# Per-head query square sums in the attention block: full-width stationary operands read from a flat, padded split buffer

A Trainium2 kernel in raw Bass, reviewed for correctness before it was run.

## The reference

~~~python
import numpy as np
import jax
import jax.numpy as jnp
def _softmax(x, axis=-1):
    return jax.nn.softmax(x, axis=axis)
def _gelu(x):
    return jax.nn.gelu(x, approximate=True)
def _silu(x):
    return jax.nn.silu(x)
def _sigmoid(x):
    return jax.nn.sigmoid(x)
def _layernorm(x, axis=-1, eps=1e-05):
    m = jnp.mean(x, axis=axis, keepdims=True)
    v = jnp.var(x, axis=axis, keepdims=True)
    return (x - m) / jnp.sqrt(v + eps)
def _scatter_add(tgt, idx, src, axis=0):
    return tgt.at[idx].add(src)
def _segment_sum(src, seg, n):
    return jax.ops.segment_sum(src, seg, n)
kernel_name = 'mk_flamingo_gated_d1_seqx_r4_8085e8'
def setup_inputs(seed: int=0):
    np.random.seed(seed)
    _w = jnp.asarray
    def _rec_inputs():
        import jax
        import jax.numpy as jnp
        _rk = jax.random.key(seed)
        x = -0.0003929 + 0.9999 * jax.random.normal(jax.random.fold_in(_rk, 1), (32, 100, 512), jnp.float32)
        _lenS = 100 - jax.random.randint(jax.random.fold_in(_rk, 7), (32,), 0, max(1, 100 // 4) + 1, jnp.int32)
        _lenS2 = 361 - jax.random.randint(jax.random.fold_in(_rk, 8), (32,), 0, max(1, 361 // 4) + 1, jnp.int32)
        _ctx_1024P = jax.random.normal(jax.random.fold_in(_rk, 11), (32, 16, 256), jnp.float32)
        _ctx_1024c = jax.random.dirichlet(jax.random.fold_in(_rk, 511), 0.3 * jnp.ones((16,), jnp.float32), (32, 361))
        _ctx_1024t = jnp.einsum('bsk,bkd->bsd', _ctx_1024c, _ctx_1024P)
        _ctx_1024t = _ctx_1024t * jax.lax.rsqrt(jnp.mean(jnp.square(_ctx_1024t)) + 1e-12) * 0.953939
        ctx_1024 = 0.000227908 + 0.99994 * (_ctx_1024t + 0.3 * jax.random.normal(jax.random.fold_in(_rk, 611), (32, 361, 256), jnp.float32))
        _g = jax.random.normal(jax.random.fold_in(_rk, 9001), (2, 1), jnp.float32)
        _g = jnp.sign(_g) * jnp.maximum(jnp.abs(_g), 1.0) + (_g == 0) * 1.0
        g_xattn = _g[0]
        g_ffn = _g[1]
        return (x, ctx_1024, g_xattn, g_ffn)
    x, ctx_1024, g_xattn, g_ffn = _rec_inputs()
    def _L0_xattn_setup():
        import jax, jax.numpy as jnp
        import numpy as np
        EPS = 1e-05
        def rmsnorm(x, g, eps=EPS):
            var = jnp.mean(jnp.square(x), axis=-1, keepdims=True)
            return x * jax.lax.rsqrt(var + eps) * g
        key = jax.random.key(seed)
        ks = jax.random.split(key, 8)
        B, Sq, Skv = (2, 1024, 128)
        dim, cdim, H, D = (512, 256, 16, 128)
        inner = H * D
        s = lambda f: 1.0 / np.sqrt(f)
        return {'hidden_states': jax.random.normal(ks[0], (B, Sq, dim), jnp.float32), 'encoder_hidden_states': jax.random.normal(ks[1], (B, Skv, cdim), jnp.float32), 'Wq': jax.random.normal(ks[2], (dim, inner), jnp.float32) * s(dim), 'Wk': jax.random.normal(ks[3], (cdim, inner), jnp.float32) * s(cdim), 'Wv': jax.random.normal(ks[4], (cdim, inner), jnp.float32) * s(cdim), 'Wo': jax.random.normal(ks[5], (inner, dim), jnp.float32) * s(inner), 'gq': jnp.ones((D,), jnp.float32), 'gk': jnp.ones((D,), jnp.float32)}
    _L0_xattn_all = _L0_xattn_setup()
    _L0_xattn_in = {k: v for k, v in _L0_xattn_all.items() if k in ('Wq', 'Wk', 'Wv', 'Wo', 'gq', 'gk')}
    del _L0_xattn_all
    def _L0_ffn_setup():
        import jax, jax.numpy as jnp
        import numpy as np
        EPS = 1e-05
        def _weight_quant(w):
            scale = jnp.clip(jnp.mean(jnp.abs(w)), EPS, None)
            wq = jnp.clip(jnp.round(w / scale), -1.0, 1.0) * scale
            return w + jax.lax.stop_gradient(wq - w)
        def _act_quant(x):
            scale = 127.0 / jnp.clip(jnp.max(jnp.abs(x), axis=-1, keepdims=True), EPS, None)
            xq = jnp.clip(jnp.round(x * scale), -128.0, 127.0) / scale
            return x + jax.lax.stop_gradient(xq - x)
        def _bitlinear(x, w):
            return jnp.einsum('...i,oi->...o', _act_quant(x), _weight_quant(w))
        key = jax.random.key(seed)
        k1, k2, k3, k4 = jax.random.split(key, 4)
        d_model, d_ffn = (512, 2048)
        B, S = (4, 512)
        x = jax.random.normal(k1, (B, S, d_model), dtype=jnp.float32)
        w_gate = jax.random.normal(k2, (d_ffn, d_model), dtype=jnp.float32) * d_model ** (-0.5)
        w_up = jax.random.normal(k3, (d_ffn, d_model), dtype=jnp.float32) * d_model ** (-0.5)
        w_down = jax.random.normal(k4, (d_model, d_ffn), dtype=jnp.float32) * d_ffn ** (-0.5)
        return {'x': x, 'w_gate': w_gate, 'w_up': w_up, 'w_down': w_down}
    _L0_ffn_all = _L0_ffn_setup()
    _L0_ffn_in = {k: v for k, v in _L0_ffn_all.items() if k in ('w_gate', 'w_up', 'w_down')}
    del _L0_ffn_all
    return {'x': x, 'ctx_1024': ctx_1024, 'g_xattn': g_xattn, 'g_ffn': g_ffn, 'L0_xattn_Wq': _L0_xattn_in['Wq'], 'L0_xattn_Wk': _L0_xattn_in['Wk'], 'L0_xattn_Wv': _L0_xattn_in['Wv'], 'L0_xattn_Wo': _L0_xattn_in['Wo'], 'L0_xattn_gq': _L0_xattn_in['gq'], 'L0_xattn_gk': _L0_xattn_in['gk'], 'L0_ffn_w_gate': _L0_ffn_in['w_gate'], 'L0_ffn_w_up': _L0_ffn_in['w_up'], 'L0_ffn_w_down': _L0_ffn_in['w_down']}
def reference(x, ctx_1024, g_xattn, g_ffn, L0_xattn_Wq, L0_xattn_Wk, L0_xattn_Wv, L0_xattn_Wo, L0_xattn_gq, L0_xattn_gk, L0_ffn_w_gate, L0_ffn_w_up, L0_ffn_w_down):
    import jax
    import jax.numpy as jnp
    def _L0_xattn_ref(hidden_states, encoder_hidden_states, Wq, Wk, Wv, Wo, gq, gk):
        import jax, jax.numpy as jnp
        import numpy as np
        EPS = 1e-05
        def rmsnorm(x, g, eps=EPS):
            var = jnp.mean(jnp.square(x), axis=-1, keepdims=True)
            return x * jax.lax.rsqrt(var + eps) * g
        B, Sq, _ = hidden_states.shape
        Skv = encoder_hidden_states.shape[1]
        D = gq.shape[0]
        H = Wq.shape[1] // D
        scale = 1.0 / np.sqrt(D)
        q = (hidden_states @ Wq).reshape(B, Sq, H, D)
        k = (encoder_hidden_states @ Wk).reshape(B, Skv, H, D)
        v = (encoder_hidden_states @ Wv).reshape(B, Skv, H, D)
        q = rmsnorm(q, gq)
        k = rmsnorm(k, gk)
        scores = jnp.einsum('bqhd,bkhd->bhqk', q, k) * scale
        attn = jax.nn.softmax(scores, axis=-1)
        out = jnp.einsum('bhqk,bkhd->bqhd', attn, v)
        out = out.reshape(B, Sq, H * D)
        return out @ Wo
    def _L0_ffn_ref(x, w_gate, w_up, w_down):
        import jax, jax.numpy as jnp
        import numpy as np
        EPS = 1e-05
        def _weight_quant(w):
            scale = jnp.clip(jnp.mean(jnp.abs(w)), EPS, None)
            wq = jnp.clip(jnp.round(w / scale), -1.0, 1.0) * scale
            return w + jax.lax.stop_gradient(wq - w)
        def _act_quant(x):
            scale = 127.0 / jnp.clip(jnp.max(jnp.abs(x), axis=-1, keepdims=True), EPS, None)
            xq = jnp.clip(jnp.round(x * scale), -128.0, 127.0) / scale
            return x + jax.lax.stop_gradient(xq - x)
        def _bitlinear(x, w):
            return jnp.einsum('...i,oi->...o', _act_quant(x), _weight_quant(w))
        gate = _bitlinear(x, w_gate)
        up = _bitlinear(x, w_up)
        return _bitlinear(jax.nn.silu(gate) * up, w_down)
    x = x + jnp.tanh(g_xattn[0]) * _L0_xattn_ref(_layernorm(x, axis=-1), ctx_1024, L0_xattn_Wq, L0_xattn_Wk, L0_xattn_Wv, L0_xattn_Wo, L0_xattn_gq, L0_xattn_gk)
    x = x + jnp.tanh(g_ffn[0]) * _L0_ffn_ref(_layernorm(x, axis=-1), L0_ffn_w_gate, L0_ffn_w_up, L0_ffn_w_down)
    return x
_drawn_inputs = setup_inputs
def setup_inputs(seed=0):
    import zlib
    import numpy as np
    out = dict(_drawn_inputs(seed))
    spreads = {'L0_xattn_gq': (1.0, 0.2), 'L0_xattn_gk': (1.0, 0.569)}
    factors = {}
    for name, (base, spread) in spreads.items():
        noise = np.random.default_rng([zlib.crc32(name.encode()), seed]).standard_normal(out[name].shape)
        drawn = base * np.exp(spread * noise) if base else spread * noise
        out[name] = jnp.asarray(drawn.astype(out[name].dtype))
    for name, factor in factors.items():
        out[name] = (out[name] * factor).astype(out[name].dtype)
    return out
~~~

## The kernel before

This version passed the check below.

Parts that the change does not touch are left out, as marked.

~~~python
import concourse.bass as bass
from concourse import mybir
from contextlib import ExitStack
F32 = mybir.dt.float32
BF16 = mybir.dt.bfloat16
ALU = mybir.AluOpType
ACT = mybir.ActivationFunctionType
AX_X = mybir.AxisListType.X
EPS = 1e-5
ROUND = 1.5 * 2.0 ** 23
QMAX = 127.0
def started(value):
    return not isinstance(value, int) or value > 0
def product(pe, out, w_hi, w_lo, m_hi, m_lo, first, last):
    pe.matmul(out, w_hi, m_hi, start=first, stop=False)
    pe.matmul(out, w_hi, m_lo, start=False, stop=False)
    return pe.matmul(out, w_lo, m_hi, start=False, stop=last)
def attention_block(nc, x, ctx, g_xattn, wq, wk, wv, wo, gq, gk, x1, wk_split, wq_split, w_scale, w_ffn, w_tern):
    B, SQ, DM = x.shape
    _, SK, DC = ctx.shape
    D = gq.shape[0]
    INNER = wq.shape[1]
    H = INNER // D
    P = 128
    PAIRS = B // 2
    QT = 2 * SQ
    G = 4
    NG = H // G
    UNITS = 2 * NG
    CM = DM // P
    CC = DC // P
    KVT = -(-SK // P)
    KV = [min(P, SK - t * P) for t in range(KVT)]
    SKP = SK + SK % 2
    SKF = KVT * P
    SQR = -(-SQ // 16) * 16
    NT = DM // P
    TWO = 2
    QD = G // TWO
    YB = NT // TWO
    PIECE = INNER // 2
    MATRICES, W_COLS = w_ffn.shape[0] // P, w_ffn.shape[1]
    CHUNKS = 16
    CHUNK = W_COLS // CHUNKS
    SUM_PAIR, TERN_PAIR = 1, 8
    assert (TERN_PAIR - SUM_PAIR - 1) * UNITS >= MATRICES * CHUNKS <= (PAIRS - 1 - TERN_PAIR) * UNITS
    ctx_rows = ctx.rearrange("b s d -> (b s) d")
    x_rows = x.rearrange("b s d -> (b s) d")
    def shared_uses(first, last):
        order = []
        if first:
            order += [("x", 0), ("x", 1)]
            for u in (UNITS - 3, UNITS - 1):
                order += [("q", u, k) for k in range(QD)] + [("qss", u)]
            order += [("m", UNITS, 0), ("m", UNITS, 1)]
        for u in [] if first else range(1, UNITS, 2):
            v = u + 1
            if more_queries(u, last):
                order += [("q", u, 0)]
            if more_queries(u, last):
                order += [("q", u, 1)]
# ... lines 62 to 80 left out
    AT_FIRST = {k: n for n, k in enumerate(shared_uses(True, False))}
    AT_LOOP = {k: n for n, k in enumerate(shared_uses(False, False))}
    AT_LAST = {k: n for n, k in enumerate(shared_uses(False, True))}
    USES = len(AT_LOOP)
# ... lines 85 to 107 left out
    with ExitStack() as stack:
        def sb(name, shape, dt):
            return stack.enter_context(nc.sbuf_tensor(name, shape, dt))
        def sem(name):
            return stack.enter_context(nc.semaphore(name))
        wk_hi, wk_lo = wk_split[:, 0, :, :], wk_split[:, 1, :, :]
        wq_hi, wq_lo = wq_split[:, 0, :, :], wq_split[:, 1, :, :]
        wv_hi, wv_lo = sb("wv_hi", [P, CC, INNER], BF16), sb("wv_lo", [P, CC, INNER], BF16)
        wo_hi, wo_lo = sb("wo_hi", [P, H, DM], BF16), sb("wo_lo", [P, H, DM], BF16)
        early = sb("early", [P, 3 * PIECE], F32)
        prob = early[0:SQ, 0:2 * G * SK].rearrange("p (b h s) -> p b h s", b=2, h=G)
        pT = sb("pT", [P, 2, QD, 2, TWO, KVT, SQR], BF16)
        uT = sb("uT", [P, 2, CC, G, QT], BF16)
        uT_hi, uT_lo = uT[:, 0, :, :, :], uT[:, 1, :, :, :]
        lent_p = pT[:, :, :, :, :, :, :].rearrange("p b k a h t q -> p (b k a h t q)").bitcast(F32)
        lent_u = uT[:, :, :, :, :].rearrange("p a c h q -> p (a c h q)").bitcast(F32)
        slots = [early[:, k * PIECE:(k + 1) * PIECE] for k in range(3)]
        slots += [lent_p[:, k * PIECE:(k + 1) * PIECE] for k in range(2)] + [lent_u[:, 0:PIECE]]
        STAGES = len(slots)
        khat, ksq = sb("khat", [P, 2, G * D], F32), sb("ksq", [P, 2, G * D], F32)
        ctx_early = khat[:, :, :].rearrange("p a n -> p (a n)")[:, 0:KVT * DC].rearrange("p (t d) -> p t d", t=KVT)
        ksplit = sb("ksplit", [P, KVT, 2, G * D], BF16)
        kT = sb("kT", [P, 2, 2, G, SKF], BF16)
        ctx_raw = sb("ctx_raw", [P, KVT, DC], F32)
        nat = sb("nat", [P, 2, 2, KVT, 2, DC], BF16)
        ctxT = sb("ctxT", [P, 2, 2, CC, SKF], BF16)
        xin = sb("xin", [SQ, 2, DM], F32)
        xT_hi, xT_lo = sb("xT_hi", [P, CM, QT], BF16), sb("xT_lo", [P, CM, QT], BF16)
        qT_hi, qT_lo = sb("qT_hi", [P, 2, G, QT], BF16), sb("qT_lo", [P, 2, G, QT], BF16)
        qsq, qsq_split = sb("qsq", [P, TWO, QT], F32), sb("qsq_split", [P, 2, G, QT], BF16)
        qsq_hi, qsq_lo = qsq_split[:, 0, :, :], qsq_split[:, 1, :, :]
        psplit = sb("psplit", [SQR, QD, 2, TWO, SKF], BF16)
        oT_hi, oT_lo = sb("oT_hi", [P, G, QT], BF16), sb("oT_lo", [P, G, QT], BF16)
        assert NT == G
        yT = qsq_split[:, :, :, :].rearrange("p a h q -> p (a h q)").bitcast(F32).rearrange("p (m q) -> p m q", m=NT)
        xres = sb("xres", [SQ, 2, DM], F32)
        w_raw, w_out = sb("w_raw", [P, CHUNK], F32), sb("w_out", [P, CHUNK], BF16)
        w_abs, w_part = sb("w_abs", [P, MATRICES, CHUNKS], F32), sb("w_part", [P, MATRICES], F32)
        w_ones, w_inv = early[:, 2 * G * SK:2 * G * SK + P], sb("w_inv", [P, MATRICES], F32)
        ident, ones = sb("ident", [P, P], F32), sb("ones", [P, 2], BF16)
        minus_half, zeros = sb("minus_half", [P, 2 * G], F32), sb("zeros", [P, P], BF16)
        g_row = sb("g_row", [P, 3], F32)
        gqk, gate = sb("gqk", [P, 1], F32), sb("gate", [P, 1], F32)
        ln_st, ln_mv = sb("ln_st", [SQ, 2, 6], F32), sb("ln_mv", [SQ, 2, 2], F32)
        ln_var, ln_rstd = sb("ln_var", [SQ, 2], F32), sb("ln_rstd", [SQ, 2], F32)
        kss, kvar, krs = (sb(n, [P, 2, G], F32) for n in ("kss", "kvar", "krs"))
        qvar, qrs = sb("qvar", [SQ, 2 * G], F32), sb("qrs", [SQ, 2, 2 * G], F32)
        nmax, nbias = sb("nmax", [SQ, 2, G], F32), sb("nbias", [SQ, 2, G], F32)
        den, rden = sb("den", [SQ, 2, G], F32), sb("rden", [SQ, 2, G], F32)
        def bank(name):
            return stack.enter_context(nc.psum_tensor(name, [P, 512], F32))
        keys_ps = [bank(f"keys_ps{n}") for n in range(2)]
        score_ps = [bank(f"score_ps{n}") for n in range(2)]
        shared_ps = [bank(f"shared_ps{n}") for n in range(2)]
        y_ps = [bank(f"y_ps{n}") for n in range(YB)]
        w_in = [sem(f"w_in{n}") for n in range(STAGES)]
        w_hi_done, w_lo_done = sem("w_hi_done"), sem("w_lo_done")
        consts_ready, ident_zero, small_in = sem("consts_ready"), sem("ident_zero"), sem("small_in")
        gqk_ready, gate_ready = sem("gqk_ready"), sem("gate_ready")
        ctx_in = [sem(f"ctx_in{b}") for b in range(2)]
        x_in = [sem(f"x_in{b}") for b in range(2)]
        xres_in = [sem(f"xres_in{b}") for b in range(2)]
        x1_out = [sem(f"x1_out{b}") for b in range(2)]
        nat_hi_done, nat_ready, nat_zero = sem("nat_hi_done"), sem("nat_ready"), sem("nat_zero")
        ctxT_in = [sem(f"ctxT_in{b}") for b in range(2)]
        ln_st_done, ln_mv_done = sem("ln_st_done"), sem("ln_mv_done")
        ln_var_done, ln_rstd_done, xhat_ready = sem("ln_var_done"), sem("ln_rstd_done"), sem("xhat_ready")
        keys_done, ksq_done, kss_done = sem("keys_done"), sem("ksq_done"), sem("kss_done")
        kvar_done, krs_done, khat_done = sem("kvar_done"), sem("krs_done"), sem("khat_done")
        k_hi_done, k_lo_done = sem("k_hi_done"), sem("k_lo_done")
        kT_in = [sem(f"kT_in{b}") for b in range(2)]
        scored, nmax_done, nbias_done = sem("scored"), sem("nmax_done"), sem("nbias_done")
        exp_done, rden_done = sem("exp_done"), sem("rden_done")
        p_hi_done, p_lo_done = sem("p_hi_done"), sem("p_lo_done")
        pT_in = [sem(f"pT_in{b}") for b in range(2)]
        shared_done, shared_free = sem("shared_done"), sem("shared_free")
        xT_hi_done, u_hi_done = sem("xT_hi_done"), sem("u_hi_done")
        q_hi_done, q_sq_done, o_hi_done = sem("q_hi_done"), sem("q_sq_done"), sem("o_hi_done")
        q_sqhi_done, q_sqlo_done = sem("q_sqhi_done"), sem("q_sqlo_done")
        qrs_done, y_done, y_free, p_zero = sem("qrs_done"), sem("y_done"), sem("y_free"), sem("p_zero")
        y_turned, y_added = sem("y_turned"), sem("y_added")
        w_raw_in, w_summed, w_ones_ready, w_part_done, w_total_done = (
            sem(n) for n in ("w_raw_in", "w_summed", "w_ones_ready", "w_part_done", "w_total_done"))
        w_scale_done, w_inv_done, w_scaled, w_clipped, w_rounded, w_tern_out, w_tern_in = (
            sem(n) for n in ("w_scale_done", "w_inv_done", "w_scaled", "w_clipped", "w_rounded", "w_tern_out", "w_tern_in"))
        pieces = []
        for w, hi, lo, n in ((wk, wk_hi, wk_lo, CC), (wq, wq_hi, wq_lo, CM), (wv, wv_hi, wv_lo, CC)):
            for c in range(n):
                for cols in (slice(a, a + PIECE) for a in range(0, INNER, PIECE)):
                    pieces.append((w[c * P:(c + 1) * P, cols], hi[:, c, cols], lo[:, c, cols]))
            if hi is wk_hi:
                WK_PIECES = len(pieces)
            if hi is wq_hi:
                WQ_PIECES = len(pieces)
        wo_heads = wo.rearrange("(h p) n -> p h n", p=P)
        PER = PIECE // DM
        for h in range(0, H, PER):
            pieces.append((wo_heads[:, h:h + PER, :], wo_hi[:, h:h + PER, :], wo_lo[:, h:h + PER, :]))
        def staged(n, like):
            s = slots[n % STAGES]
            return s if len(like.shape) == 2 else s.rearrange("p (h n) -> p h n", h=PER)
        block = stack.enter_context(nc.Block())
        @block.sync
        def _(sp):
# ... lines 212 to 248 left out
            for b in range(2):
                load_x(0, b, xin, x_in)
            for n, (src, hi, lo) in enumerate(pieces):
                if n == STAGES:
                    sp.wait_ge(nat_zero, 1)
                    turn_ctx(0, 0, 0), turn_ctx(0, 1, 0)
                if n >= STAGES:
                    sp.wait_ge(w_lo_done, n - STAGES + 1)
                sp.dma_start(staged(n, hi), src).then_inc(w_in[n % STAGES], 16)
                if n == WQ_PIECES + STAGES - 1:
                    for u in (UNITS, UNITS + 1):
# ... lines 260 to 266 left out
            def chunk_at(n):
                return slice(n // CHUNKS * P, (n // CHUNKS + 1) * P), slice(n % CHUNKS * CHUNK, (n % CHUNKS + 1) * CHUNK)
            def load_chunk(i, u):
                n, m = sum_chunk_of(i, u), tern_chunk_of(i, u)
# ... lines 271 to 285 left out
            def load_ternary(u):
# ... lines 287 to 291 left out
                for m, part, parts in {4: ((0, 0, 4),), 5: ((0, 1, 4),), 6: ((0, 2, 4), (0, 3, 4), (1, 0, 4)),
                                       7: ((1, 1, 4), (1, 2, 4), (1, 3, 4)), 8: ((2, 0, 2), (2, 1, 2))}.get(u, ()):
                    if m == 2 and part == 0:
                        sp.wait_ge(keys_done, tile(PAIRS - 1, UNITS - 1, KVT - 1) + 1)
                    cols = slice(part * (W_COLS // parts), (part + 1) * (W_COLS // parts))
                    dst = gate_up[:, m, cols] if m < 2 else down[:, cols]
                    sp.dma_start(dst, w_tern[m * P:(m + 1) * P, cols]).then_inc(w_tern_in, 16)
# ... lines 299 to 334 left out
        def _(eng):
            pe = nc.tensor
            def shared_bank(i, key):
                n, k = use(i, key)
# ... lines 339 to 341 left out
            def keys(i, u, t):
# ... lines 343 to 346 left out
                if started(n - 1):
                    eng.wait_ge(khat_done, n - 1)
                cols = slice(t * P, t * P + KV[t])
                for c in range(CC):
                    last = product(pe, keys_ps[(u + t) % 2][0:KV[t], :], ctxT[:, b, 0, c, cols], ctxT[:, b, 1, c, cols],
                                   wk_hi[:, c, hg * G * D:(hg + 1) * G * D], wk_lo[:, c, hg * G * D:(hg + 1) * G * D],
                                   c == 0, c == CC - 1)
                last.then_inc(keys_done, 1)
            def scores(i, u, h):
# ... lines 356 to 359 left out
                if started(n - 1):
                    eng.wait_ge(exp_done, n - 1)
                qs = slice(b * SQ, (b + 1) * SQ)
                product(pe, score_ps[h % 2][0:SQ, 0:SK], qT_hi[:, g, h, qs], qT_lo[:, g, h, qs],
                        kT[:, b, 0, h, 0:SK], kT[:, b, 1, h, 0:SK], True, True).then_inc(scored, 1)
            def mixed(i, u, c, par):
                v = u % UNITS
                b, r = v % 2, par if u < UNITS else 1 - par
                ps = shared_bank(i, ("m", u, c))
                if c == 0:
                    eng.wait_ge(nat_ready, ((i + u // UNITS) * 2 + b + 1) * KVT)
                    eng.wait_ge(pT_in[b], probs_turned(i, u))
                for t in range(KVT):
                    cols, rows = slice(c * P, (c + 1) * P), slice(0, KV[t])
                    last = product(pe, ps[:, 0:G * SQ], nat[rows, r, b, t, 0, cols], nat[rows, r, b, t, 1, cols],
                                   pT[rows, b, :, 0, :, t, 0:SQ], pT[rows, b, :, 1, :, t, 0:SQ], t == 0, t == KVT - 1)
                last.then_inc(shared_done, 1)
            def turn_x(i, b):
                ps = shared_bank(i, ("x", b))
                eng.wait_ge(xhat_ready, (i + 1) * 2 + b + 1)
                for c in range(CM):
                    last = pe.transpose(ps[:, c * SQ:(c + 1) * SQ], xin[:, b, c * P:(c + 1) * P], ident[0:SQ, 0:SQ])
                last.then_inc(shared_done, 1)
            def queries(i, u, k):
                hg = (u + 3) // 2
                ps = shared_bank(i, ("q", u, k))
                if hg == NG and k == 0:
                    eng.wait_ge(shared_free, use(i, ("x", 1))[0] + 1)
                for j in range(TWO):
                    h = hg % NG * G + k * TWO + j
                    for c in range(CM):
                        last = product(pe, ps[:, j * QT:(j + 1) * QT], wq_hi[:, c, h * D:(h + 1) * D],
                                       wq_lo[:, c, h * D:(h + 1) * D], xT_hi[:, c, :], xT_lo[:, c, :],
                                       c == 0, c == CM - 1)
                last.then_inc(shared_done, 1)
            def query_squares(i, u):
                ps = shared_bank(i, ("qss", u))
                eng.wait_ge(q_sqlo_done, i * (NG * QD) + ((u + 3) // 2 + 1) * QD)
                for b in range(2):
                    for h in range(G):
                        out, qs = ps[0:SQ, b * G + h:b * G + h + 1], slice(b * SQ, (b + 1) * SQ)
                        pe.matmul(out, qsq_hi[:, h, qs], ones[:, 0:1], start=True, stop=False)
                        last = pe.matmul(out, qsq_lo[:, h, qs], ones[:, 0:1], start=False, stop=True)
                last.then_inc(shared_done, 1)
            def heads_out(i, u, k):
                hg = (u - 2) // 2
                ps = shared_bank(i, ("o", u, k))
                if k == 0:
                    eng.wait_ge(shared_free, use(i, ("m", u - 1, CC - 1))[0] + 1)
                for j in range(TWO):
                    h = k * TWO + j
                    cols = slice((hg * G + h) * D, (hg * G + h + 1) * D)
                    for c in range(CC):
                        last = product(pe, ps[:, j * QT:(j + 1) * QT], wv_hi[:, c, cols], wv_lo[:, c, cols],
                                       uT_hi[:, c, h, :], uT_lo[:, c, h, :], c == 0, c == CC - 1)
                last.then_inc(shared_done, 1)
            def project(i, u, m):
                hg = (u - 2) // 2
                out = y_ps[m // TWO][:, m % TWO * QT:(m % TWO + 1) * QT]
                if hg == 0 and m % TWO == 0:
                    eng.wait_ge(y_added, i * 2 + 1)
                    if i == TERN_PAIR - 1:
                        eng.wait_ge(w_scale_done, 1)
                    pe.matmul(y_ps[m // TWO][:, 0:TWO * QT], zeros[:, :], wk_hi[:, 0, 0:TWO * QT],
                              start=True, stop=False)
                for h in range(G):
                    if m == 0 and h % TWO == 0:
                        eng.wait_ge(shared_free, use(i, ("o", u, h // TWO))[0] + 1)
                    last = product(pe, out, wo_hi[:, hg * G + h, m * P:(m + 1) * P],
                                   wo_lo[:, hg * G + h, m * P:(m + 1) * P], oT_hi[:, h, :], oT_lo[:, h, :],
                                   False, hg == NG - 1 and h == G - 1 and m % TWO == TWO - 1)
                if hg == NG - 1 and m % TWO == TWO - 1:
                    last.then_inc(y_done, 1)
            def turn_y(i, b):
                eng.wait_ge(y_free, (i + 1) * YB)
                for m in range(NT):
                    last = pe.transpose(y_ps[b][0:SQ, m * P:(m + 1) * P], yT[:, m, b * SQ:(b + 1) * SQ], ident[:, :])
                last.then_inc(y_turned, 1)
            def weight_totals(i):
                eng.wait_ge(w_ones_ready, 1)
                eng.wait_ge(w_part_done, 1)
                eng.wait_ge(y_added, i * 2 + 1)
                pe.matmul(y_ps[0][:, 0:MATRICES], w_ones[:, :], w_part[:, :], start=True,
                          stop=True).then_inc(w_total_done, 1)
            def first_turn(i, u):
                keys(i, u + 2, 0), keys(i, u + 2, 1)
# ... lines 446 to 515 left out
        def _(eng):
# ... lines 517 to 551 left out
            def queries_square(i, u, k):
                n, p = use(i, ("q", u, k))
                ps, heads = shared_ps[p][:, 0:TWO * QT].rearrange("p (h q) -> p h q", h=TWO), slice(k * TWO, (k + 1) * TWO)
                eng.wait_ge(shared_done, n + 1)
                if started(i * (NG * QD) + (u + 3) // 2 * QD + k):
                    eng.wait_ge(q_sqlo_done, i * (NG * QD) + (u + 3) // 2 * QD + k)
                act.activation(qsq[:, :, :], ps, ACT.Square).then_inc(q_sq_done, 1)
                act.activation(qsq_hi[:, heads, :], ps, ACT.Square).then_inc(q_sqhi_done, 1)
            def queries_hi(i, u, k):
                n, p = use(i, ("q", u, k))
                g, heads = (u + 3) // 2 % 2, slice(k * TWO, (k + 1) * TWO)
                eng.wait_ge(shared_done, n + 1)
                ps = shared_ps[p][:, 0:TWO * QT].rearrange("p (h q) -> p h q", h=TWO)
                act.activation(qT_hi[:, g, heads, :], ps, ACT.Copy, scale=gqk[:, 0:1]).then_inc(q_hi_done, 1)
            def heads_out_hi(i, u, k):
                n, p = use(i, ("o", u, k))
                eng.wait_ge(shared_done, n + 1)
                copy(oT_hi[:, k * TWO:(k + 1) * TWO, :],
                     shared_ps[p][:, 0:TWO * QT].rearrange("p (h q) -> p h q", h=TWO)).then_inc(o_hi_done, 1)
            def weight_chunk(i, u):
                n, m = sum_chunk_of(i, u), tern_chunk_of(i, u)
# ... lines 573 to 661 left out
            def weights_hi(first, end):
                for n in range(first, end):
                    src, hi, lo = pieces[n]
                    eng.wait_ge(w_in[n % STAGES], 16 * (n // STAGES + 1))
                    copy(hi, staged(n, hi)).then_inc(w_hi_done, 1)
            weights_hi(0, WK_PIECES)
            eng.wait_ge(gqk_ready, 1)
# ... lines 669 to 686 left out
        def _(eng):
            dve = nc.vector
            def low(out, in_, hi):
                return dve.tensor_tensor(out, in_, hi, ALU.subtract)
            def sum_keys(i, u, t):
# ... lines 692 to 704 left out
            def row_max(i, u, h):
                b = u % 2
                eng.wait_ge(scored, head(i, u, h) + 1)
                dve.tensor_reduce(nmax[:, b, h:h + 1], score_ps[h % 2][0:SQ, 0:SK], AX_X, ALU.max,
                                  negate=True).then_inc(nmax_done, 1)
            def row_bias(i, u, h):
                v = u % UNITS
# ... lines 712 to 763 left out
            def heads_out_lo(i, u, k):
                n, p = use(i, ("o", u, k))
                eng.wait_ge(o_hi_done, i * (NG * QD) + ((u - 2) // 2 * QD + k + 1))
                low(oT_lo[:, k * TWO:(k + 1) * TWO, :],
                    shared_ps[p][:, 0:TWO * QT].rearrange("p (h q) -> p h q", h=TWO),
                    oT_hi[:, k * TWO:(k + 1) * TWO, :]).then_inc(shared_free, 1)
            def project_out(i, k):
                eng.wait_ge(y_done, i * YB + k + 1)
                dve.tensor_copy(yT[:, k * TWO:(k + 1) * TWO, :],
                                y_ps[k][:, 0:TWO * QT].rearrange("p (h q) -> p h q", h=TWO)).then_inc(y_free, 1)
            def residual(i, b):
                eng.wait_ge(y_turned, i * 2 + (b + 1))
# ... lines 776 to 886 left out
            def weights_lo(first, end):
                for n in range(first, end):
                    src, hi, lo = pieces[n]
                    eng.wait_ge(w_hi_done, n + 1)
                    low(lo, staged(n, hi), hi).then_inc(w_lo_done, 1)
            weights_lo(0, WK_PIECES)
            eng.wait_ge(nat_ready, 2 * KVT)
# ... lines 894 to 915 left out
        def _(eng):
            pool = nc.gpsimd
            def key_scale(i, u, t):
                k, n = (u + t) % 2, tile(i, u, t)
                eng.wait_ge(kss_done, n + 1)
                pool.tensor_scalar(kvar[0:KV[t], k, :], kss[0:KV[t], k, :], 1.0 / D, EPS,
                                   ALU.mult, ALU.add).then_inc(kvar_done, 1)
                eng.wait_ge(kvar_done, n + 1)
                pool.tensor_tensor(krs[0:KV[t], k, :], kvar[0:KV[t], k, :], minus_half[0:KV[t], 0:G],
                                   ALU.pow).then_inc(krs_done, 1)
            def keys_lo(i, u, t):
                eng.wait_ge(k_hi_done, tile(i, u, t) + 1)
                pool.tensor_tensor(ksplit[0:KV[t], t, 1, :], khat[0:KV[t], (u + t) % 2, :], ksplit[0:KV[t], t, 0, :],
                                   ALU.subtract).then_inc(k_lo_done, 1)
            def query_squares_lo(i, u, k):
                heads = slice(k * TWO, (k + 1) * TWO)
                n = i * (NG * QD) + ((u + 3) // 2 * QD + k + 1)
                eng.wait_ge(q_sq_done, n)
                eng.wait_ge(q_sqhi_done, n)
                pool.tensor_tensor(qsq_lo[:, heads, :], qsq[:, :, :], qsq_hi[:, heads, :],
                                   ALU.subtract).then_inc(q_sqlo_done, 1)
            def query_scale(i, u):
                n, k = use(i, ("qss", u))
                eng.wait_ge(shared_free, n + 1)
                pool.tensor_tensor(qrs[:, (u + 3) // 2 % 2, :], qvar[:, :], minus_half[0:SQ, 0:2 * G],
                                   ALU.pow).then_inc(qrs_done, 1)
            def deviation(i, b):
                n = (i + 1) * 2 + b + 1
                eng.wait_ge(ln_mv_done, n)
                pool.tensor_scalar(ln_var[:, b:b + 1], ln_mv[:, b, 1:2], EPS, None,
                                   ALU.add).then_inc(ln_var_done, 1)
                eng.wait_ge(ln_var_done, n)
                pool.tensor_tensor(ln_rstd[:, b:b + 1], ln_var[:, b:b + 1], minus_half[0:SQ, 0:1],
                                   ALU.pow).then_inc(ln_rstd_done, 1)
            def split_ctx(j, b, t, par, raw):
                n = (j * 2 + b) * KVT + t
                if t == 0:
                    eng.wait_ge(ctx_in[b], (j + 1) * 32)
                    if not (isinstance(j, int) and j == 0):
                        eng.wait_ge(shared_done, use(j - 1, ("m", 1, CC - 1))[0] + 1)
                pool.tensor_copy(nat[0:KV[t], par, b, t, 0, :], raw[0:KV[t], t, :]).then_inc(nat_hi_done, 1)
                eng.wait_ge(nat_hi_done, n + 1)
                pool.tensor_tensor(nat[0:KV[t], par, b, t, 1, :], raw[0:KV[t], t, :], nat[0:KV[t], par, b, t, 0, :],
                                   ALU.subtract).then_inc(nat_ready, 1)
            def round_chunk(i, u):
                m = tern_chunk_of(i, u)
                if (i, u) == (SUM_PAIR, 1):
                    eng.wait_ge(w_lo_done, len(pieces))
                    pool.memset(w_ones[:, :], 1.0).then_inc(w_ones_ready, 1)
                if m is not None:
                    eng.wait_ge(w_scaled, m + 1)
                    pool.tensor_scalar(w_raw[:, :], w_raw[:, :], ROUND + 1.0, ROUND - 1.0,
                                       ALU.min, ALU.max).then_inc(w_clipped, 1)
                    if m > 0:
                        eng.wait_ge(w_tern_out, m * 16)
                    eng.wait_ge(w_clipped, m + 1)
                    pool.tensor_scalar(w_out[:, :], w_raw[:, :], -ROUND, 1.0, ALU.add, ALU.mult).then_inc(w_rounded, 1)
            def first_turn(i, u):
                key_scale(i, u + 2, 0), key_scale(i, u + 2, 1), keys_lo(i, u + 2, 0)
                key_scale(i, u + 2, 2), keys_lo(i, u + 2, 1), keys_lo(i, u + 2, 2)
            def two_turns(i, u):
# ... lines 977 to 1001 left out
                if kv:
                    key_scale(i, v + 2, 1), keys_lo(i, v + 2, 0)
                if new_ctx:
                    split_ctx(i + 1, b, 1, 1 - par, ctx_raw)
                if kv:
                    key_scale(i, v + 2, 2)
                if u == 1 and not last:
                    deviation(i, 0)
                if kv:
                    keys_lo(i, v + 2, 1), keys_lo(i, v + 2, 2)
                round_chunk(i, v)
                if new_ctx:
                    split_ctx(i + 1, b, 2, 1 - par, ctx_raw)
            pool.memset(ident[:, :], 0.0).then_inc(ident_zero, 1)
            pool.memset(ones[:, :], 1.0).then_inc(consts_ready, 1)
            pool.memset(minus_half[:, :], -0.5).then_inc(consts_ready, 1)
            pool.memset(ksplit[:, KVT - 1, :, :], 0.0).then_inc(consts_ready, 1)
            pool.memset(nat[:, :, :, KVT - 1, :, :], 0.0).then_inc(nat_zero, 1)
            eng.wait_ge(nat_zero, 1)
            eng.wait_ge(ident_zero, 1)
            pool.affine_select(out=ident[:, :], in_=ident[:, :], compare_op=ALU.not_equal, fill=1.0, base=0,
                               pattern=[[-1, P]], channel_multiplier=1).then_inc(consts_ready, 1)
            pool.memset(zeros[:, :], 0.0).then_inc(p_zero, 1)
            pool.memset(psplit[:, :, :, :, :], 0.0).then_inc(p_zero, 1)
            eng.wait_ge(p_zero, 2)
            eng.wait_ge(consts_ready, 4)
            eng.sem_inc(consts_ready, 2)
            for b, raw in enumerate((ctx_raw, ctx_early)):
                for t in range(KVT):
                    split_ctx(0, b, t, 0, raw)
            deviation(-1, 0), deviation(-1, 1)
            for u in range(UNITS, UNITS + 2):
                key_scale(-1, u, 0), key_scale(-1, u, 1), keys_lo(-1, u, 0)
                key_scale(-1, u, 2), keys_lo(-1, u, 1), keys_lo(-1, u, 2)
            for u in (UNITS - 3, UNITS - 1):
                query_squares_lo(-1, u, 0), query_squares_lo(-1, u, 1)
                query_scale(-1, u)
            first_turn(-1, UNITS)
            for i in range(PAIRS):
                for u in range(1, UNITS, 2):
                    two_turns(i, u)
def ffn_block(nc, x1, g_ffn, wk_split, wq_split, wscale, out):
    TOK, DM = x1.shape
    P = 128
    F = wq_split.shape[3]
    TILES = TOK // P
    CM, FT = DM // P, F // P
    CH = 512
    FC = F // CH
    OB = CH // P
    HB = 2 * OB
    HG = FT // HB
    HALF = HB * P
    assert TOK % P == 0 and TILES % 2 == 1 and TILES > 5 and HG == 2
    TURNS = (TILES - 5) // 2
    with ExitStack() as stack:
        def sb(name, shape, dt):
            return stack.enter_context(nc.sbuf_tensor(name, shape, dt))
        def sem(name):
            return stack.enter_context(nc.semaphore(name))
# ... lines 1062 to 1080 left out
        def bank(name, dt=F32):
            return stack.enter_context(nc.psum_tensor(name, [P, 2048 // mybir.dt.size(dt)], dt))
# ... lines 1083 to 1150 left out
        def _(eng):
            pool = nc.gpsimd
            pool.memset(minus_half[:, :], -0.5).then_inc(consts_ready, 1)
            eng.wait_ge(consts_ready, 1)
            def deviation(t):
                eng.wait_ge(mv_done, t + 1)
                eng.sem_inc(pool_passed, 1)
                pool.tensor_scalar(var[:, :], mv[:, 1:2], EPS, None, ALU.add).then_inc(var_done, 1)
                eng.wait_ge(var_done, t + 1)
                pool.tensor_tensor(rstd[:, :], var[:, :], minus_half[:, :], ALU.pow).then_inc(rstd_done, 1)
            def step(t, s, ahead):
                if ahead >= 4:
# ... lines 1163 to 1167 left out
        def _(eng):
            pe = nc.tensor
            def gate_up(t, s):
                eng.wait_ge(xqT_in[s], (t - s) * 8 + 16)
                for f in range(FC):
                    for w, ps, free, done in ((gT, gate_ps, sil_done, gate_done), (uT, up_ps, hid_done, up_done)):
                        if started(t * FC + (f - 1)):
                            eng.wait_ge(free, t * FC + (f - 1))
                        for c in range(CM):
                            last = pe.matmul(ps[f % 2][:, :], xqT[:, s, c, :], w[:, c, f * CH:(f + 1) * CH],
                                             start=c == 0, stop=c == CM - 1)
                        last.then_inc(done, 1)
            def down(t, s):
                eng.wait_ge(res_done, t + 1)
                for f in range(FT):
                    if f % HB == 0:
                        eng.wait_ge(hT_in[s][f // HB], (t - s) * 8 + 16)
                    last = pe.matmul(down_ps[s][:, :], hT[:, s, f, :], dT[:, f, :], start=f == 0, stop=f == FT - 1)
                last.then_inc(down_done, 1)
            def step(t, s, ahead):
# ... lines 1188 to 1194 left out
        def _(eng):
# ... lines 1196 to 1211 left out
            def quantise(t, s, a):
                cols = slice(a * HALF, (a + 1) * HALF)
                eng.wait_ge(hinv_done, t + 1)
                act.activation(hid[:, s, cols], hid[:, s, cols], ACT.Copy, bias=ROUND,
                               scale=hinv[:, s:s + 1]).then_inc(hq_done, 1)
            def cast_hidden(t, s, a):
                cols = slice(a * HALF, (a + 1) * HALF)
                eng.wait_ge(hq_done, t * 2 + (a + 1))
                if isinstance(t, int) and t >= 2:
# ... lines 1221 to 1257 left out
        def _(eng):
# ... lines 1259 to 1265 left out
            def x_quant(t, s):
# ... lines 1267 to 1270 left out
                dve.tensor_reduce(xmax[:, :], xin[:, s, :], AX_X, ALU.max,
                                  apply_absolute_value=True).then_inc(xmax_done, 1)
                eng.wait_ge(xmax_done, t + 1)
                dve.tensor_scalar(xstep[:, :], xmax[:, :], EPS, 1.0 / QMAX, ALU.max, ALU.mult).then_inc(xstep_done, 1)
# ... lines 1275 to 1281 left out
            def hidden(t, s):
# ... lines 1283 to 1285 left out
                for f in range(FC):
# ... lines 1287 to 1292 left out
                    dve.tensor_reduce(hmaxs[:, f:f + 1], hid[:, s, cols], AX_X, ALU.max,
                                      apply_absolute_value=True).then_inc(hmaxs_done, 1)
            def hidden_scale(t, s):
                eng.wait_ge(hmaxs_done, (t + 1) * FC)
# ... lines 1297 to 1337 left out
def build(nc, x, ctx, g_xattn, g_ffn, wq, wk, wv, wo, gq, gk, w_ffn, out):
    B, SQ, DM = x.shape
    P, INNER = 128, wq.shape[1]
    x1 = nc.dram_tensor("x1_rows", [B * SQ, DM], F32, kind="Internal").ap()
    w_tern = nc.dram_tensor("w_tern", list(w_ffn.shape), BF16, kind="Internal").ap()
    with ExitStack() as stack:
        wk_split = stack.enter_context(nc.sbuf_tensor("wk_split", [P, 2, wk.shape[0] // P, INNER], BF16))
        wq_split = stack.enter_context(nc.sbuf_tensor("wq_split", [P, 2, wq.shape[0] // P, INNER], BF16))
        w_scale = stack.enter_context(nc.sbuf_tensor("w_scale", [P, w_ffn.shape[0] // P], F32))
        attention_block(nc, x, ctx, g_xattn, wq, wk, wv, wo, gq, gk, x1, wk_split, wq_split, w_scale, w_ffn, w_tern)
        ffn_block(nc, x1, g_ffn, wk_split, wq_split, w_scale, out.rearrange("b s d -> (b s) d"))
_INS = ["x", "ctx_1024", "g_xattn", "g_ffn", "L0_xattn_Wq", "L0_xattn_Wk", "L0_xattn_Wv", "L0_xattn_Wo",
        "L0_xattn_gq", "L0_xattn_gk"]
_FFN = ["L0_ffn_w_gate", "L0_ffn_w_up", "L0_ffn_w_down"]
def kernel(**inputs):
# ... lines 1353 to 1357 left out
    for name in _INS:
        a = np.ascontiguousarray(inputs[name])
        arrays[f"in_{name}"] = a
        args.append(nc.dram_tensor(f"in_{name}", a.shape, mybir.dt.from_np(a.dtype), kind="ExternalInput").ap())
# ... lines 1362 to 1364 left out
    args.append(nc.dram_tensor("in_ffn", w.shape, mybir.dt.from_np(w.dtype), kind="ExternalInput").ap())
    out = nc.dram_tensor("out", inputs["x"].shape, F32, kind="ExternalOutput").ap()
# ... lines 1367 to 1370 left out
~~~

## The change

The sums of squares behind the query RMS norm come from tiny matmuls whose stationary operand was 100 columns wide. The change widens each to 128 columns, the width that the tensor engine can load with its fast weight path. The split squares become one flat row of high and low halves with a zeroed tail, so the last head's wider slice stays inside the buffer. The extra columns only fill output rows 100 to 127, which the norm does not use.

~~~diff
--- before.py
+++ after.py
@@ -33,8 +33,9 @@
     KV = [min(P, SK - t * P) for t in range(KVT)]
     SKP = SK + SK % 2
     SKF = KVT * P
     SQR = -(-SQ // 16) * 16
+    PAD = -(-(P - SQ) // 16) * 16
     NT = DM // P
     TWO = 2
     QD = G // TWO
     YB = NT // TWO
@@ -133,14 +134,15 @@
         ctxT = sb("ctxT", [P, 2, 2, CC, SKF], BF16)
         xin = sb("xin", [SQ, 2, DM], F32)
         xT_hi, xT_lo = sb("xT_hi", [P, CM, QT], BF16), sb("xT_lo", [P, CM, QT], BF16)
         qT_hi, qT_lo = sb("qT_hi", [P, 2, G, QT], BF16), sb("qT_lo", [P, 2, G, QT], BF16)
-        qsq, qsq_split = sb("qsq", [P, TWO, QT], F32), sb("qsq_split", [P, 2, G, QT], BF16)
-        qsq_hi, qsq_lo = qsq_split[:, 0, :, :], qsq_split[:, 1, :, :]
+        qsq, qsq_split = sb("qsq", [P, TWO, QT], F32), sb("qsq_split", [P, 2 * G * QT + PAD], BF16)
+        qsq_hi, qsq_lo = (qsq_split[:, a * G * QT:(a + 1) * G * QT].rearrange("p (h q) -> p h q", h=G)
+                          for a in range(2))
         psplit = sb("psplit", [SQR, QD, 2, TWO, SKF], BF16)
         oT_hi, oT_lo = sb("oT_hi", [P, G, QT], BF16), sb("oT_lo", [P, G, QT], BF16)
         assert NT == G
-        yT = qsq_split[:, :, :, :].rearrange("p a h q -> p (a h q)").bitcast(F32).rearrange("p (m q) -> p m q", m=NT)
+        yT = qsq_split[:, 0:2 * G * QT].bitcast(F32).rearrange("p (m q) -> p m q", m=NT)
         xres = sb("xres", [SQ, 2, DM], F32)
         w_raw, w_out = sb("w_raw", [P, CHUNK], F32), sb("w_out", [P, CHUNK], BF16)
         w_abs, w_part = sb("w_abs", [P, MATRICES, CHUNKS], F32), sb("w_part", [P, MATRICES], F32)
         w_ones, w_inv = early[:, 2 * G * SK:2 * G * SK + P], sb("w_inv", [P, MATRICES], F32)
@@ -182,9 +184,9 @@
         pT_in = [sem(f"pT_in{b}") for b in range(2)]
         shared_done, shared_free = sem("shared_done"), sem("shared_free")
         xT_hi_done, u_hi_done = sem("xT_hi_done"), sem("u_hi_done")
         q_hi_done, q_sq_done, o_hi_done = sem("q_hi_done"), sem("q_sq_done"), sem("o_hi_done")
-        q_sqhi_done, q_sqlo_done = sem("q_sqhi_done"), sem("q_sqlo_done")
+        q_sqhi_done, q_sqlo_done, sq_zero = sem("q_sqhi_done"), sem("q_sqlo_done"), sem("sq_zero")
         qrs_done, y_done, y_free, p_zero = sem("qrs_done"), sem("y_done"), sem("y_free"), sem("p_zero")
         y_turned, y_added = sem("y_turned"), sem("y_added")
         w_raw_in, w_summed, w_ones_ready, w_part_done, w_total_done = (
             sem(n) for n in ("w_raw_in", "w_summed", "w_ones_ready", "w_part_done", "w_total_done"))
@@ -396,11 +398,11 @@
                 ps = shared_bank(i, ("qss", u))
                 eng.wait_ge(q_sqlo_done, i * (NG * QD) + ((u + 3) // 2 + 1) * QD)
                 for b in range(2):
                     for h in range(G):
-                        out, qs = ps[0:SQ, b * G + h:b * G + h + 1], slice(b * SQ, (b + 1) * SQ)
-                        pe.matmul(out, qsq_hi[:, h, qs], ones[:, 0:1], start=True, stop=False)
-                        last = pe.matmul(out, qsq_lo[:, h, qs], ones[:, 0:1], start=False, stop=True)
+                        out, hi, lo = ps[:, b * G + h:b * G + h + 1], h * QT + b * SQ, (G + h) * QT + b * SQ
+                        pe.matmul(out, qsq_split[:, hi:hi + P], ones[:, 0:1], start=True, stop=False)
+                        last = pe.matmul(out, qsq_split[:, lo:lo + P], ones[:, 0:1], start=False, stop=True)
                 last.then_inc(shared_done, 1)
             def heads_out(i, u, k):
                 hg = (u - 2) // 2
                 ps = shared_bank(i, ("o", u, k))
@@ -1022,8 +1024,10 @@
             pool.affine_select(out=ident[:, :], in_=ident[:, :], compare_op=ALU.not_equal, fill=1.0, base=0,
                                pattern=[[-1, P]], channel_multiplier=1).then_inc(consts_ready, 1)
             pool.memset(zeros[:, :], 0.0).then_inc(p_zero, 1)
             pool.memset(psplit[:, :, :, :, :], 0.0).then_inc(p_zero, 1)
+            pool.memset(qsq_split[:, 2 * G * QT:], 0.0).then_inc(sq_zero, 1)
+            eng.wait_ge(sq_zero, 1)
             eng.wait_ge(p_zero, 2)
             eng.wait_ge(consts_ready, 4)
             eng.sem_inc(consts_ready, 2)
             for b, raw in enumerate((ctx_raw, ctx_early)):
~~~

## The check

The check is the build for the chip, then a run in the instruction-level simulator with its race detector on. The run must end, and the outputs must be finite and agree with the reference within bounds. The ways it can end:

A. it passes
B. a data race: two accesses to the same memory (SBUF, PSUM or DRAM) that nothing orders, a PSUM bank conflict among them
C. a semaphore race: a wait that different increments can meet, or an increment or clear that is not ordered with a wait and can change what the wait sees
D. deadlock or hang: instructions wait on each other for ever, whether the build finds the cycle, the simulator stops, or the run times out
E. NaN or inf turns up in an output or on the way
F. wrong values: finite, but they differ from the reference by more than the check allows
G. a read of memory that was never written or still holds another tile's data, or an access out of bounds
H. the build refuses the kernel: no space, an operand or instruction that the hardware rules do not allow, or a check of the builder such as low-precision accumulation
I. the chip stops the program with an error

## The review, before the run

The sizes are SQ=100, QT=200, G=4, P=128, so PAD = ceil(28/16)*16 = 32 and `qsq_split` has 1632 bf16 columns.

**Indices.** High slices start at `h * QT + b * SQ`, at most 700, and end at 828. Low slices start at `(G + h) * QT + b * SQ`, at most 1500, and end at 1628. Both fit in 1632. The first 100 columns of each slice are the old `qs` columns of the same head, so output rows 0..99 keep their values. The 28 extra columns are the other batch, the next head, the start of the low half, or the pad.

**Uninitialised reads.** `query_squares` waits for `q_sqlo_done` at `i * (NG * QD) + ((u + 3) // 2 + 1) * QD`. In the prologue that is 2 for u=5 and 4 for u=7. Each turn runs k=0 and k=1 over all four heads, so columns 0..1599 are written in both halves before any widened read. Stale `yT` float bits cannot be read as bf16.

The pad is written once by `pool.memset(qsq_split[:, 2 * G * QT:], 0.0)`. Pool then waits on `sq_zero` before any `query_squares_lo`, whose completion raises `q_sqlo_done`. The tensor engine's wait therefore covers the memset transitively. Nothing else writes the pad, because `yT` stops at column 1600.

**Write after read on the squares.** Before the change, the set of matmuls already read all 1600 columns, all after one wait and all before one `last.then_inc(shared_done, 1)`. The widened slices add only the pad to that union.

The next `queries_square` waits for `shared_done` of a later use, and Pool's low write follows `q_sqhi_done`. `project_out` overwrites the high half for k=0 and the low half for k=1. The high slice at 700..827 crosses that boundary. The old code interleaved reads of both halves, so the whole group already had to precede the first overwrite.

**PSUM.** Output grows from `ps[0:SQ, ...]` to `ps[:, ...]` in the same eight columns. `shared_bank` still gates bank reuse. Full-height readers of earlier uses already overlapped rows 0..99, so no new pair of accesses appears. The Trainium skill's PSUM page says a starting matmul clears by 32-partition quadrant. M=100 already rounded to 128, so the cleared region is the same. Each two-matmul group closes before the next opens. `qvar` has only SQ partitions, so rows 100..127 should not be consumed; they hold finite sums anyway.

**Views.** `qsq_hi` and `qsq_lo` rebuild as [128, 4, 200] with unit inner step. `yT` bitcasts a slice with pitch 1632 bf16, which is 816 floats, and 800 floats split as 4 by 200. It is now a bitcast of a partial row, where the other visible bitcasts cover whole tensors. Offset and pitch divide evenly, so it should build.

**Semaphores.** `sq_zero` gets one increment and one wait on Pool. The attention block declares about 78 semaphores, under the 256 on the core, of which some are reserved. No other count changes, and no new cycle appears because Pool waits only on its own memset.

**Space, the least trusted place.** Summing every `sb` call plus the three tensors in `build` gives about 212,332 bytes per partition before. Rounding small tensors to 32 bytes makes it about 212,576. The Trainium skill's SBUF page leaves about 208 KiB, or 212,992 bytes. The extra 64 bytes bring the total to about 212,640, leaving at most a few hundred bytes. It fits, unless hidden constant tensors take more than that. The 64-byte growth keeps later tensors, including `psplit`, 32-byte aligned for the DMA transpose.

**Operand rules.** Stationary [128, 128] bf16, moving [128, 1] and output [128, 1] are legal. Starts at multiples of 200 bytes are element-aligned. The Trainium skill's TensorE page asks for 128 columns and a non-fp32 dtype for the fast load, and names no start alignment.

**Numerics.** Used rows see the same products in the same order.

Chances: A 0.88, B 0.02, C 0.005, D 0.01, E 0.01, F 0.01, G 0.015, H 0.045, I 0.005.

Forecast: A

## The result

The version passed the check. It also gave the right result on a Trainium2 chip.

## An earlier try

An earlier version of this change produced NaN or inf:

~~~text
NonfiniteError: qsq_split has 9 nan elements, 0.054931640625%
~~~

From that version to this one:

~~~diff
--- before.py
+++ after.py
@@ -129,25 +129,25 @@
         ctx_early = khat[:, :, :].rearrange("p a n -> p (a n)")[:, 0:KVT * DC].rearrange("p (t d) -> p t d", t=KVT)
         ksplit = sb("ksplit", [P, KVT, 2, G * D], BF16)
         kT = sb("kT", [P, 2, 2, G, SKF], BF16)
         ctx_raw = sb("ctx_raw", [P, KVT, DC], F32)
         nat = sb("nat", [P, 2, 2, KVT, 2, DC], BF16)
         ctxT = sb("ctxT", [P, 2, 2, CC, SKF], BF16)
         xin = sb("xin", [SQ, 2, DM], F32)
         xT_hi, xT_lo = sb("xT_hi", [P, CM, QT], BF16), sb("xT_lo", [P, CM, QT], BF16)
         qT_hi, qT_lo = sb("qT_hi", [P, 2, G, QT], BF16), sb("qT_lo", [P, 2, G, QT], BF16)
-        qsq, qsq_split = sb("qsq", [P, TWO, QT], F32), sb("qsq_split", [P, 2, G * QT + PAD], BF16)
-        qsq_hi, qsq_lo = (qsq_split[:, a, 0:G * QT].rearrange("p (h q) -> p h q", h=G) for a in range(2))
+        qsq, qsq_split = sb("qsq", [P, TWO, QT], F32), sb("qsq_split", [P, 2 * G * QT + PAD], BF16)
+        qsq_hi, qsq_lo = (qsq_split[:, a * G * QT:(a + 1) * G * QT].rearrange("p (h q) -> p h q", h=G)
+                          for a in range(2))
         psplit = sb("psplit", [SQR, QD, 2, TWO, SKF], BF16)
         oT_hi, oT_lo = sb("oT_hi", [P, G, QT], BF16), sb("oT_lo", [P, G, QT], BF16)
         assert NT == G
-        yT = qsq_split[:, :, :].rearrange("p a n -> p (a n)").bitcast(F32)[:, 0:NT * QT].rearrange(
-            "p (m q) -> p m q", m=NT)
+        yT = qsq_split[:, 0:2 * G * QT].bitcast(F32).rearrange("p (m q) -> p m q", m=NT)
         xres = sb("xres", [SQ, 2, DM], F32)
         w_raw, w_out = sb("w_raw", [P, CHUNK], F32), sb("w_out", [P, CHUNK], BF16)
         w_abs, w_part = sb("w_abs", [P, MATRICES, CHUNKS], F32), sb("w_part", [P, MATRICES], F32)
         w_ones, w_inv = early[:, 2 * G * SK:2 * G * SK + P], sb("w_inv", [P, MATRICES], F32)
         ident, ones = sb("ident", [P, P], F32), sb("ones", [P, 2], BF16)
         minus_half, zeros = sb("minus_half", [P, 2 * G], F32), sb("zeros", [P, P], BF16)
         g_row = sb("g_row", [P, 3], F32)
         gqk, gate = sb("gqk", [P, 1], F32), sb("gate", [P, 1], F32)
         ln_st, ln_mv = sb("ln_st", [SQ, 2, 6], F32), sb("ln_mv", [SQ, 2, 2], F32)
@@ -393,21 +393,21 @@
                         last = product(pe, ps[:, j * QT:(j + 1) * QT], wq_hi[:, c, h * D:(h + 1) * D],
                                        wq_lo[:, c, h * D:(h + 1) * D], xT_hi[:, c, :], xT_lo[:, c, :],
                                        c == 0, c == CM - 1)
                 last.then_inc(shared_done, 1)
             def query_squares(i, u):
                 ps = shared_bank(i, ("qss", u))
                 eng.wait_ge(q_sqlo_done, i * (NG * QD) + ((u + 3) // 2 + 1) * QD)
                 for b in range(2):
                     for h in range(G):
-                        out, qs = ps[:, b * G + h:b * G + h + 1], slice(h * QT + b * SQ, h * QT + b * SQ + P)
-                        pe.matmul(out, qsq_split[:, 0, qs], ones[:, 0:1], start=True, stop=False)
-                        last = pe.matmul(out, qsq_split[:, 1, qs], ones[:, 0:1], start=False, stop=True)
+                        out, hi, lo = ps[:, b * G + h:b * G + h + 1], h * QT + b * SQ, (G + h) * QT + b * SQ
+                        pe.matmul(out, qsq_split[:, hi:hi + P], ones[:, 0:1], start=True, stop=False)
+                        last = pe.matmul(out, qsq_split[:, lo:lo + P], ones[:, 0:1], start=False, stop=True)
                 last.then_inc(shared_done, 1)
             def heads_out(i, u, k):
                 hg = (u - 2) // 2
                 ps = shared_bank(i, ("o", u, k))
                 if k == 0:
                     eng.wait_ge(shared_free, use(i, ("m", u - 1, CC - 1))[0] + 1)
                 for j in range(TWO):
                     h = k * TWO + j
                     cols = slice((hg * G + h) * D, (hg * G + h + 1) * D)
@@ -1019,19 +1019,19 @@
             pool.memset(minus_half[:, :], -0.5).then_inc(consts_ready, 1)
             pool.memset(ksplit[:, KVT - 1, :, :], 0.0).then_inc(consts_ready, 1)
             pool.memset(nat[:, :, :, KVT - 1, :, :], 0.0).then_inc(nat_zero, 1)
             eng.wait_ge(nat_zero, 1)
             eng.wait_ge(ident_zero, 1)
             pool.affine_select(out=ident[:, :], in_=ident[:, :], compare_op=ALU.not_equal, fill=1.0, base=0,
                                pattern=[[-1, P]], channel_multiplier=1).then_inc(consts_ready, 1)
             pool.memset(zeros[:, :], 0.0).then_inc(p_zero, 1)
             pool.memset(psplit[:, :, :, :, :], 0.0).then_inc(p_zero, 1)
-            pool.memset(qsq_split[:, :, G * QT:], 0.0).then_inc(sq_zero, 1)
+            pool.memset(qsq_split[:, 2 * G * QT:], 0.0).then_inc(sq_zero, 1)
             eng.wait_ge(sq_zero, 1)
             eng.wait_ge(p_zero, 2)
             eng.wait_ge(consts_ready, 4)
             eng.sem_inc(consts_ready, 2)
             for b, raw in enumerate((ctx_raw, ctx_early)):
                 for t in range(KVT):
                     split_ctx(0, b, t, 0, raw)
             deviation(-1, 0), deviation(-1, 1)
             for u in range(UNITS, UNITS + 2):
~~~

## Which parts matter

Each of these was run through the same check:

- the change without its part at lines 400 to 402 (from `out, qs = ps[0:SQ, b * G + h:b * G + h + 1], slice(b * SQ, (b + 1) * S`) of the kernel before: passed the check
- the change without its part at lines 1026 to 1026 (from `eng.wait_ge(p_zero, 2)`) of the kernel before: read memory that it had not written, or went out of bounds ("RuntimeError: Attempt to read data for sbuf tensor qsq_split (id: 29) accessed memory that's partially uninitialized")

## Why

The widened reads stay inside one row. High slices end at 700 + 128 = 828. Low slices end at 1500 + 128 = 1628 of the 1632 columns in `sb("qsq_split", [P, 2 * G * QT + PAD], BF16)`. The first 100 columns of each slice are those of the old `qs`, so output rows 0..99 receive the same products. A stationary column feeds only its own output row, so the 28 extra columns reach rows 100..127, and `qvar` has only `SQ` rows.

**The view that shares the buffer.** This is the riskiest place, and the earlier try decides it. That version declared `[P, 2, G * QT + PAD]`, which puts a pad of 32 columns after each half, at flat columns 800..831 and 1632..1663. Its `yT` was still the first `NT * QT` = 800 floats of the flat row, which are bf16 columns 0..1599. So `yT` lay across the high pad. `project_out` with k=1 writes floats 400..799, which start at flat column 800, and the pad's zeros were gone after the first such write.

Nothing restored them, because `queries_square` writes only columns 0..799 of the high half. The high slice for h=3, b=1 covers 700..827 and took in 28 columns of float halves read as bf16.

The error agrees with this. Nine elements at 0.054931640625 % is 9 of 16384, which is one 128 by 128 operand. Those 28 columns hold 14 low float halves on each of 128 partitions, 1792 in all. If their bits are arbitrary, about 1 in 256 has an all-ones exponent, or about 7. The message does not name the trip or the slice.

The flat layout removes the overlap. The high half's overrun now falls on the first low columns, which are rewritten squares. The only pad is at 1600..1631, and `yT = qsq_split[:, 0:2 * G * QT]` stops at 1599.

**Fresh squares before each group.** `eng.wait_ge(q_sqlo_done, i * (NG * QD) + ((u + 3) // 2 + 1) * QD)` asks for 2 at i=-1, u=5 and for 4 at u=7. Each such turn rewrites all four heads in both halves, so columns 0..1599 hold squares, not `yT`, when any slice is read.

**The pad's first write.** Only one of the 16 slices reads the pad: the low one for h=3, b=1, which takes columns 1600..1627. With the part at line 1026 left out, the check stopped on "partially uninitialized" memory in `qsq_split`. The memset is therefore needed to pass this check.

It is ordered before the read through Pool. Pool waits on `sq_zero`, later runs `query_squares_lo`, and that raises the `q_sqlo_done` which the tensor engine awaits. The left-out part held both the memset and its wait, so the memset without the wait was not run.

**Reuse.** Before the change, the 16 matmuls already read all 1600 columns after one wait and before one `last.then_inc(shared_done, 1)`. The wider slices add only the pad to that set, and the pad is never written again. The existing waits therefore still order every overwrite, and the race detector found nothing.

**The matmul part left out.** With the old operands restored on the new layout, the check also passed. The layout is sound without the widening. The widening is not needed for correct values and is what makes the pad's contents matter.

No run shows whether the earlier version would have given right outputs without the finite check, or how much SBUF space is left.

## On a chip

This version also gave the right result on a Trainium2 chip, so for values the result above closes what a simulator pass leaves open on that run. Whether the 128-column operands load faster there is not shown, because no timing is given.

## The review in hindsight

The forecast of A was right. The step that decided it was short: "Nothing else writes the pad, because `yT` stops at column 1600." Together with "Stale `yT` float bits cannot be read as bf16", it names the property that the earlier try lacked. The review also saw that the memset is covered by the wait on `q_sqlo_done` through Pool, and the run without that part shows the memset is needed to pass the check.

The ranking of risks can be questioned, though the result does not show it wrong for this version. The review called space "the least trusted place" and gave H 0.045 against 0.01 for E. The close neighbour of this code failed with NaN, through the alias between `yT` and the padded buffer. The alias and the pad's position deserved the longest working, with the columns of each `project_out` write set against each widened slice.

## What to carry to other kernels

When a read is widened past the data that it needs, list every column it now touches and name the last writer of each, including writers through another view of the same buffer. A pad zeroed once can be counted on to stay zero only if no later write reaches it through any view, so work out where each pad falls in the flat row before trusting the memset. Values that a matmul like these reads still have to be written and finite to pass this check, even where they reach only unused output rows.
